# A change to a kernel

A Trainium2 kernel in raw Bass. Each change is traced through the code before it is run; then its result is given, and at the end why.

## The inputs

From the reference program:

~~~python
kernel_name = 'mk_adaln_ffn_d4_seqx_r8_ef7d70'
~~~

The reference program's inputs, by name, type and shape:

~~~text
x: float32 [4, 256, 256]
fside_BxSxS_0: float32 [4, 256, 256]
cond_512: float32 [4, 64]
L0_cond_w: float32 [256]
L0_cond_u: float32 [256]
L0_ffn_router_w: float32 [16, 256]
L0_ffn_w_gate: float32 [16, 256, 176]
L0_ffn_w_up: float32 [16, 256, 176]
L0_ffn_w_down: float32 [16, 176, 256]
L0_ffn_sh_gate: float32 [256, 704]
L0_ffn_sh_up: float32 [256, 704]
L0_ffn_sh_down: float32 [704, 256]
L0_ffn_sh_gate_w: float32 [256, 1]
L1_cond_w: float32 [256]
L1_cond_u: float32 [256]
L1_ffn_W_gate: float32 [16, 256]
L1_ffn_W_qkv: float32 [768, 256]
L2_cond_w: float32 [256]
L2_cond_u: float32 [256]
L2_ffn_weight: bfloat16 [256, 256]
L2_ffn_bias: bfloat16 [256]
L3_cond_w: float32 [256]
L3_cond_u: float32 [256]
L3_ffn_wg: float32 [256, 8]
L3_ffn_w1: float32 [8, 128, 256]
L3_ffn_w2: float32 [8, 256, 128]
~~~

## The kernel

This version passes the check below. Parts that the changes do not touch are left out, as marked.

~~~python
from contextlib import ExitStack
import numpy as np
import concourse.bass as bass
from concourse import mybir
from concourse.alu_op_type import AluOpType as ALU
F32 = mybir.dt.float32
F32R = mybir.dt.float32r
BF16 = mybir.dt.bfloat16
FP8 = mybir.dt.float8e4
ACT = mybir.ActivationFunctionType
AX = mybir.AxisListType
P = 128
LAYERS = 4
B, T, C, TE = 4, 256, 256, 64
N = B * T
CH = C // P
COLS = CH * N
HB = CH * B
PAIR = 2 * T
PAIRS = HB // 2
PAIR_ORDER = (0, 2, 1, 3)
Q4 = 512
TILES = N // P
E0, I_MOE, I_SH, K0 = 16, 176, 704, 4
GATES = E0 + 1
ROWS0 = E0 * I_MOE + I_SH
CHUNKS = -(-ROWS0 // (2 * P)) * 2
WCOLS = 2 * CH * P + C
RAWCOLS = WCOLS + P
HEADS, HD = 16, 16
# ... lines 31 to 34 left out
REP = 4
HROWS = REP * HD
VGAP = 3 * HD
VW = 3 * VGAP + 2 * HD
GROUPS = 6
PCOLS = GROUPS * Q4
BLOCKS = 2 * B
CAP = 30.0
LOW = -3.0e38
def at_least(eng, sem, value):
    if isinstance(value, int) and value <= 0:
        return
    eng.wait_ge(sem, value)
def build(nc, a, out):
    ctx = ExitStack()
    with ctx:
        def sb(name, shape, dt=F32):
            return ctx.enter_context(nc.sbuf_tensor(name, shape, dt))
        def sem(name):
            return ctx.enter_context(nc.semaphore(name))
        bank = [ctx.enter_context(nc.psum_tensor(f"bank{i}", [P, Q4], F32)) for i in range(8)]
        x = sb("x", [P, COLS])
        f = sb("f", [P, COLS])
        mix = sb("mix", [P, LAYERS * COLS])
# ... lines 59 to 75 left out
        EP = E0 + 8
# ... lines 77 to 85 left out
        ident = sb("ident", [P, P])
        identb = sb("identb", [P, P], BF16)
        rw = sb("rw", [P, CH, GATES])
        w1raw = sb("w1raw", [P, CH, 3 * C])
# ... lines 90 to 106 left out
        def sb0(name, shape, dt=F32):
            return own0.enter_context(nc.sbuf_tensor(name, shape, dt))
# ... lines 109 to 113 left out
        df = sb0("df", [P, 2, PAIR])
# ... lines 115 to 126 left out
        def sb1(name, shape, dt=F32):
            return own1.enter_context(nc.sbuf_tensor(name, shape, dt))
# ... lines 129 to 145 left out
        def sb2(name, shape, dt=F32):
            return own2.enter_context(nc.sbuf_tensor(name, shape, dt))
# ... lines 148 to 166 left out
        t_num = sem("t_num")
        d_small = sem("d_small")
# ... lines 169 to 179 left out
        p_den = sem("p_den")
# ... lines 181 to 183 left out
        v_dscan = sem("v_dscan")
        v_nscan = sem("v_nscan")
        v_guard = sem("v_guard")
        v_den = sem("v_den")
        v_mix = sem("v_mix")
        c_sig = sem("c_sig")
        s_ready = sem("s_ready")
# ... lines 191 to 262 left out
        HALF_IT = CHUNKS // 2
        def seq(buf, col, n=T):
            return buf[:, bass.ds(col, n)] if not isinstance(col, int) else buf[:, col:col + n]
        def mixed(l, col, n):
            return mix[:, bass.ds(l * COLS + col, n)]
        def forward(v, l, p, st, den, j):
            src, fw, done = (ek, df, v_dscan) if den else (ekv, nf, v_nscan)
            d = decay_c[:, bass.ds(l * HB + p * 2 + j, 1)].to_broadcast([P, T])
            v.tensor_tensor_scan(out=fw[:, st, j * T:(j + 1) * T], data0=d, data1=src[:, p * PAIR + j * T:p * PAIR + (j + 1) * T],
                                 initial=0.0, op0=ALU.mult, op1=ALU.add).then_inc(done, 1)
        def backward(v, l, p, st, den, j):
            src, bw, done = (ek, db, v_dscan) if den else (ekv, nb, v_nscan)
            d = decay_c[:, bass.ds(l * HB + p * 2 + j, 1)].to_broadcast([P, T - 1])
            data = src[:, p * PAIR + j * T:p * PAIR + (j + 1) * T]
            rev = slice((j + 1) * T - 2, j * T - 1 if j else None, -1)
            v.tensor_tensor_scan(out=bw[:, st, rev], data0=data[:, T - 1:0:-1], data1=d,
                                 initial=0.0, op0=ALU.add, op1=ALU.mult).then_inc(done, 1)
        def scans(v, l, p, st, den):
            for j in range(2):
                forward(v, l, p, st, den, j)
                backward(v, l, p, st, den, j)
        def guard_den(v, st, part):
            cut = slice(part * T, (part + 1) * T)
            v.tensor_scalar(out=df[:, st, cut], in0=df[:, st, cut], scalar1=1e-8, scalar2=None,
                            op0=ALU.max).then_inc(v_guard, 1)
        def invert_den(v, st, part, quarter, k):
            cut = slice(part * T + quarter * P, part * T + (quarter + 1) * P)
            v.wait_ge(v_guard, 2 * k + part + 1)
            v.reciprocal(df[:, st, cut], df[:, st, cut]).then_inc(v_den, 1)
        def finish_mix(v, l, p, st, num):
            for j in range(2):
                cut = slice(j * T, (j + 1) * T)
                v.scalar_tensor_tensor(out=mixed(l, p * PAIR + j * T, T), in0=num[:, cut],
                                       scalar=tmul_c[:, p * 2 + j:p * 2 + j + 1], in1=df[:, st, cut],
                                       op0=ALU.mult, op1=ALU.mult).then_inc(v_mix, 1)
        def pool_dkv(g, l, p, st):
            g.tensor_tensor(out=dkv[:, st, :], in0=mixed(l, p * PAIR, PAIR), in1=f[:, p * PAIR:(p + 1) * PAIR],
                            op=ALU.mult).then_inc(p_dkv, 1)
        def pool_sums(g, l, p, st, k):
            g.wait_ge(v_dscan, 4 * (k + 1))
            g.tensor_tensor(out=df[:, st, :], in0=df[:, st, :], in1=db[:, st, :], op=ALU.add).then_inc(p_dsum, 1)
            g.wait_ge(c_ek, 2)
            g.wait_ge(p_dsum, k + 1)
            g.tensor_tensor(out=df[:, st, :], in0=df[:, st, :], in1=mixed(l, p * PAIR, PAIR), op=ALU.add).then_inc(p_den, 1)
            g.wait_ge(v_nscan, 4 * (k + 1))
            g.tensor_tensor(out=nf[:, st, :], in0=nf[:, st, :], in1=nb[:, st, :], op=ALU.add).then_inc(p_nsum, 1)
            g.wait_ge(p_nsum, k - PAIRS + 1)
            g.tensor_tensor(out=nf[:, st, :], in0=nf[:, st, :], in1=dkv[:, st, :], op=ALU.add).then_inc(p_num, 1)
        def chunk(i):
            return slice(PAIR_ORDER[i] * Q4, (PAIR_ORDER[i] + 1) * Q4)
        def of_batch(buf, b, layer=0):
            return buf[:, layer * COLS:(layer + 1) * COLS].rearrange("p (h n) -> p h n", h=CH)[:, :, b * T:(b + 1) * T]
        def halves(buf):
            return buf.rearrange("p (h n) -> p h n", h=CH)
        def sigmoid_of(c, l, i):
            c.wait_ge(v_x, (i + 1) if l == 1 else 4 + TILES + i + 1)
            c.wait_ge(s_ready, 4 * l + i - 1)
            c.activation(sig[:, i % 2, :], x[:, chunk(i)], ACT.Sigmoid).then_inc(c_sig, 1)
        def high_of(c, l, i):
            c.wait_ge(s_ready, 4 * l + i + 1)
            c.activation(s_hi[:, chunk(i)], s[:, chunk(i)], ACT.Copy).then_inc(c_shi, 1)
        R0 = 33
        R3 = R0 + 9
        ALIST = [[(r, m, nm) for m in range(0, 8, nm) for r in range(2)] for nm in (4, 2)]
        BLIST = [(kc, r, m, nm) for kc, nm in ((0, 2), (1, 4)) for m in range(0, 4, nm) for r in range(2)]
        AHEAD = 3
        ASTEPS = [[[0], [1], [2], [3], [], []], [[0, 1], [2, 3], [4], [5], [6], [7]]]
        EARLY = {5: [(0, gi) for gi in range(4)], 6: [(1, gi) for gi in range(4)], 7: [(1, gi) for gi in range(4, 8)]}
        def a_before(t):
            return sum(len(ALIST[i % 2]) for i in range(t))
        def p_at(buf, k, kc, r, m, nm):
            w = T if kc == 0 else P
            at = (0 if kc == 0 else 8 * T) + (r * 4 + m) * w
            return buf[k % 2][:, at:at + nm * w]
        COND_STEPS = {1: (("add", 0), ("add", 1), ("product", 0), ("product", 1), ("add", 2), ("low", 0),
# ... lines 338 to 340 left out
        def cond_dve(v, l, add):
            for step, i in COND_STEPS[l]:
                if step == "add":
                    add(i)
                elif step == "product":
                    v.wait_ge(c_sig, 4 * l + i + 1)
                    v.wait_ge(v_mix, 8 * l + 8)
                    if l == 3:
                        v.wait_ge(v_xq, 4)
                    v.tensor_tensor(out=s[:, chunk(i)], in0=sig[:, i % 2, :],
                                    in1=mix[:, l * COLS + chunk(i).start:l * COLS + chunk(i).stop], op=ALU.mult).then_inc(s_ready, 1)
                else:
                    v.wait_ge(c_shi, (4 if l == 1 else 8) + i + 1)
# ... lines 354 to 356 left out
        def _(sp):
            sp.dma_start(temb[:, :, :], a["temb"].rearrange("(o b) t -> o b t", o=1).to_broadcast([P, B, TE])).then_inc(d_small, 16)
            sp.dma_start(wcol[:, :, :], a["w"]).then_inc(d_small, 16)
            sp.dma_start(ucol[:, :, :], a["u"]).then_inc(d_small, 16)
            for h in range(CH):
                sp.dma_start(f[:, h * N:(h + 1) * N], a["fT"][h * P:(h + 1) * P, :]).then_inc(d_f[h], 16)
            sp.dma_start(x[:, :], a["xT"].rearrange("(h p) t -> p h t", p=P)).then_inc(d_in, 16)
            sp.dma_start(rw[:, :, :], a["router"].rearrange("(k p) e -> p k e", p=P)).then_inc(d_in, 16)
            for c in range(2):
                sp.dma_start(raw[:, c, :], a["w0"][c, :, :]).then_inc(d_raw[c], 16)
            sp.dma_start(w1raw[:, :, :], a["w1"].rearrange("(k p) n -> p k n", p=P)).then_inc(d_w1, 16)
            sp.dma_start(wg1[:, :, :], a["wg1"].rearrange("(k p) n -> p k n", p=P)).then_inc(d_w1, 16)
            sp.dma_start(w2in[:, :, :], a["w2"].rearrange("(k p) n -> p k n", p=P)).then_inc(d_w23, 16)
# ... lines 370 to 385 left out
            for i, q in enumerate(PAIR_ORDER):
                sp.wait_ge(v_x, 4 + TILES + 4 + i + 1)
                h, th = q // 2, q % 2
                sp.dma_start(out[h * P:(h + 1) * P, th * Q4:(th + 1) * Q4], x[:, q * Q4:(q + 1) * Q4]).then_inc(d_out, 16)
            sp.wait_ge(d_out, 64)
        @block.scalar
        def _(c):
# ... lines 393 to 397 left out
            for h in range(CH):
                cut = slice(h * N, (h + 1) * N)
                c.wait_ge(v_cap, 2 * h + 1)
                c.activation(ek[:, cut], ek[:, cut], ACT.Exp).then_inc(c_ek, 1)
                c.wait_ge(v_cap, 2 * h + 2)
                c.activation(mix[:, cut], mix[:, cut], ACT.Exp).then_inc(c_euk, 1)
            c.wait_ge(d_in, 32)
            for p in PAIR_ORDER:
                cut = slice(p * PAIR, (p + 1) * PAIR)
                c.activation(s[:, cut], x[:, cut], ACT.Sigmoid).then_inc(c_sig, 1)
            for k, p in enumerate(PAIR_ORDER):
                cut = slice(p * PAIR, (p + 1) * PAIR)
                c.wait_ge(s_ready, k + 1)
                c.activation(s_hi[:, cut], s[:, cut], ACT.Copy).then_inc(c_shi, 1)
            c.wait_ge(d_raw[0], 16)
            c.activation(whi[0][:, :], raw[:, 0, :], ACT.Copy).then_inc(c_whi, 1)
            def exp_euk(l):
                c.wait_ge(v_cap, 2 * CH + 2 * l)
                c.activation(mixed(l, 0, COLS), mixed(l, 0, COLS), ACT.Exp).then_inc(c_euk, 1)
# ... lines 417 to 423 left out
            def body(i, first, last):
                for n in range(4):
                    ch, hf = n // 2, n % 2
                    if last and n == 1:
                        c.wait_ge(d_w1, 32)
                        c.activation(wq_hi[:, :, :], w1raw[:, :, 0:C], ACT.Copy).then_inc(c_w1, 1)
                        c.activation(wkv_hi[:, :, :], w1raw[:, :, C:3 * C], ACT.Copy).then_inc(c_w1, 1)
                    c.wait_ge(t_g, 4 * i + n + 1)
                    at_least(c, v_up, 4 * i + n - 1)
                    c.activation(sil[:, hf, :], bank[4][:, :], ACT.Silu).then_inc(c_sil, 1)
                    if first and n == 0:
                        for j in range(2):
                            c.wait_ge(t_rtr, j + 1)
                            c.activation(gate_t[:, j * Q4:(j + 1) * Q4], bank[7 - j][0:2 * GATES, :], ACT.Copy).then_inc(c_gate, 1)
                    if hf == 0 and not (last and ch == 1):
                        at_least(c, t_down, 4 * i + 2 * ch)
                        c.wait_ge(d_raw[1 - ch], 16 * (i + 1 + ch))
                        c.activation(whi[1 - ch][:, :], raw[:, 1 - ch, :], ACT.Copy).then_inc(c_whi, 1)
                    c.wait_ge(v_hid, 4 * i + n + 1)
                    at_least(c, t_down, 4 * i + n - 1)
                    c.activation(hid_hi[:, hf, :], hid[:, hf, :], ACT.Copy).then_inc(c_hhi, 1)
# ... lines 445 to 453 left out
            for n in range(4):
# ... lines 455 to 457 left out
                c.wait_ge(t_qc, n + 1)
                c.activation(qc_hi[:, n % 2, (n // 2) * Q4:(n // 2 + 1) * Q4], bank[5 + n % 2][:, :], ACT.Copy).then_inc(c_qc, 1)
            def key_copy(t):
                c.wait_ge(t_kt, t + 1)
                c.activation(keys_t[:, t * P:(t + 1) * P], bank[6 + t % 2][:, 0:P], ACT.Copy).then_inc(c_kt, 1)
            for t in range(TILES + 3):
# ... lines 464 to 467 left out
                if 1 <= t <= TILES:
                    u = t - 1
                    for j in range(2):
                        c.wait_ge(t_qs, 2 * u + j + 1)
                        c.activation(qs[:, u % 4 * 2 + j, (u // 4) * Q4:(u // 4 + 1) * Q4], bank[2 + j][:, :], ACT.Copy).then_inc(c_qs, 1)
                if t >= 3:
                    key_copy(t - 3)
            def maxima(t):
                c.wait_ge(t_nmx, t + 1)
                at_least(c, d_nmx[t % 2], 32 * (t // 2))
                c.activation(nmx_t[:, t % 2, :], bank[6][0:2 * HEADS, 0:P], ACT.Copy).then_inc(c_nmx, 1)
# ... lines 479 to 489 left out
            for b in range(B):
                c.wait_ge(v_x, 4 + 2 * b + 2)
                c.wait_ge(s_ready, 8 + b - 1)
                c.activation(halves(sig[:, b % 2, :]), of_batch(x, b), ACT.Sigmoid).then_inc(c_sig, 1)
            c.wait_ge(d_w3, 32)
            c.activation(w3a_hi[:, :, :], w3a_raw, ACT.Copy).then_inc(c_w3, 1)
            c.activation(w3b_hi[:, :, :], w3b_raw, ACT.Copy).then_inc(c_w3, 1)
            def layer2_out(i):
                c.wait_ge(t_l2, i + 1)
                at_least(c, v_y2b, i - 1)
                c.activation(y2a[:, i % 2, :], bank[PAIR_ORDER[i]][:, :], ACT.Copy, scale=scale2[:, 0:1]).then_inc(c_y2, 1)
            layer2_out(0)
            layer2_out(1)
            for i in range(4):
                sigmoid_of(c, 3, i)
                if i < 2:
                    layer2_out(i + 2)
                else:
                    high_of(c, 3, i - 2)
            high_of(c, 3, 2)
            high_of(c, 3, 3)
            def hidden3(n):
                c.wait_ge(t_h3, n + 1)
                at_least(c, v_h3, n - ACT3 + 1)
                c.activation(act3[:, n % ACT3, :], bank[4 + n % 2][:, :], ACT.Relu).then_inc(c_act3, 1)
            c.wait_ge(v_r, R3 + 3)
            c.activation(prob[:, :, 0:E3], prob[:, :, 0:E3], ACT.Exp).then_inc(c_r, 1)
            for n in range(LEAD3 - 1):
                hidden3(n)
            for j in range(2):
                c.wait_ge(t_rtr, 2 + j + 1)
                c.activation(gate3_t[:, j * Q4:(j + 1) * Q4], bank[7 - j][0:2 * E3, :], ACT.Copy).then_inc(c_gate, 1)
            hidden3(LEAD3 - 1)
            for n in range(2 * E3):
                if n + LEAD3 < 2 * E3:
                    hidden3(n + LEAD3)
                c.wait_ge(v_h3, n + 1)
                at_least(c, t_d3, n - HID3 + 1)
                c.activation(hid3_hi[:, n % HID3, :], hid3[:, n % HID3, :], ACT.Copy).then_inc(c_h3, 1)
        @block.vector
        def _(v):
            v.wait_ge(d_small, 48)
            v.tensor_reduce(out=tsum[:, :], in_=temb[:, :, :], op=ALU.add, axis=AX.X).then_inc(v_tf, 1)
            v.memset(db[:, :, T - 1::T], 0.0).then_inc(v_zero, 1)
            v.memset(nb[:, :, T - 1::T], 0.0).then_inc(v_zero, 1)
            for h in range(CH):
                cut = slice(h * N, (h + 1) * N)
                v.wait_ge(d_f[h], 16)
                v.tensor_scalar(out=ek[:, cut], in0=f[:, cut], scalar1=CAP, scalar2=None, op0=ALU.min).then_inc(v_cap, 1)
                if h == 0:
                    v.wait_ge(d_small, 48)
                v.tensor_scalar(out=mix[:, cut], in0=f[:, cut], scalar1=ucol[:, 0, h:h + 1], scalar2=CAP,
                                op0=ALU.add, op1=ALU.min).then_inc(v_cap, 1)
            v.wait_ge(c_tf, 1)
            v.tensor_scalar(out=tdecay[:, :], in0=tf[:, :], scalar1=0.5, scalar2=0.5, op0=ALU.mult, op1=ALU.add).then_inc(v_tf, 1)
            for h in range(CH):
                v.tensor_scalar(out=tmul[:, h, :], in0=tf[:, :], scalar1=0.2, scalar2=0.8, op0=ALU.mult, op1=ALU.add).then_inc(v_tf, 1)
            v.wait_ge(c_tf, 3)
            v.wait_ge(v_tf, 4)
            for b in range(B):
                v.tensor_scalar(out=decay[:, :, :, b], in0=wdec[:, :, :], scalar1=tdecay[:, b:b + 1], scalar2=None,
                                op0=ALU.mult).then_inc(v_tf, 1)
            v.wait_ge(v_tf, 8)
            for k in range(PAIRS + 1):
                if k < PAIRS:
                    p = PAIR_ORDER[k]
                    v.wait_ge(c_ek, p // 2 + 1)
                    if k >= 2:
                        v.wait_ge(t_num, k - 1)
                    scans(v, 0, p, k % 2, True)
                    v.wait_ge(p_ekv, k + 1)
                    scans(v, 0, p, k % 2, False)
                if k >= 1:
                    p = PAIR_ORDER[k - 1]
                    v.wait_ge(p_den, k)
                    for part in range(2):
                        guard_den(v, (k - 1) % 2, part)
                    for part in range(2):
                        for quarter in range(2):
                            invert_den(v, (k - 1) % 2, part, quarter, k - 1)
                    v.wait_ge(v_den, 4 * k)
                    v.wait_ge(t_num, k)
                    finish_mix(v, 0, p, (k - 1) % 2, bank[(k - 1) % 2])
                    cut = slice(p * PAIR, (p + 1) * PAIR)
                    v.wait_ge(v_mix, 2 * k)
                    v.wait_ge(c_sig, k)
                    v.tensor_tensor(out=s[:, cut], in0=s[:, cut], in1=mix[:, cut], op=ALU.mult).then_inc(s_ready, 1)
            for l in range(1, LAYERS):
                for h in range(CH):
                    cut = slice(h * N, (h + 1) * N)
                    v.tensor_scalar(out=mix[:, l * COLS + h * N:l * COLS + (h + 1) * N], in0=f[:, cut],
                                    scalar1=ucol[:, l, h:h + 1], scalar2=CAP, op0=ALU.add, op1=ALU.min).then_inc(v_cap, 1)
            v.wait_ge(c_shi, PAIRS)
            v.tensor_tensor(out=s_lo[:, COLS - PAIR:COLS], in0=s[:, COLS - PAIR:COLS], in1=s_hi[:, COLS - PAIR:COLS].bitcast(F32),
                            op=ALU.subtract).then_inc(v_slo, 1)
            v.wait_ge(t_rout, 1)
            lg = bank[7][:, :].rearrange("p (t e) -> p t e", t=TILES)[:, :, 0:E0]
            v.tensor_reduce(out=rmax[:, :], in_=lg, op=ALU.max, axis=AX.X).then_inc(v_r, 1)
            v.wait_ge(v_r, 1)
            v.tensor_tensor(out=prob[:, :, 0:E0], in0=lg, in1=rmax[:, :].unsqueeze(2).to_broadcast([P, TILES, E0]),
                            op=ALU.subtract).then_inc(v_r, 1)
            v.memset(prob[:, :, E0:EP], -1.0).then_inc(v_r, 1)
            v.wait_ge(c_r, 1)
            v.tensor_reduce(out=rsum[:, :], in_=prob[:, :, 0:E0], op=ALU.add, axis=AX.X).then_inc(v_r, 1)
            v.wait_ge(v_r, 4)
            v.reciprocal(rsum[:, :], rsum[:, :]).then_inc(v_r, 1)
            v.wait_ge(v_r, 5)
            v.tensor_tensor(out=prob[:, :, 0:E0], in0=prob[:, :, 0:E0],
                            in1=rsum[:, :].unsqueeze(2).to_broadcast([P, TILES, E0]), op=ALU.mult).then_inc(v_r, 1)
            v.wait_ge(v_r, 6)
            W = E0 + 8 - K0
            for t in range(TILES):
                v.max(out=top8[:, t, :], in_=prob[:, t, 0:W]).then_inc(v_r, 1)
            v.wait_ge(v_r, 14)
            v.memset(top8[:, :, K0:8], -1.0).then_inc(v_r, 1)
            v.wait_ge(v_r, 15)
            for t in range(TILES):
                v.match_replace(out=repl[:, t, 0:W], in_to_replace=top8[:, t, :], in_values=prob[:, t, 0:W],
                                imm_value=-2.0).then_inc(v_r, 1)
            v.tensor_reduce(out=rsum[:, :], in_=top8[:, :, 0:K0], op=ALU.add, axis=AX.X).then_inc(v_r, 1)
            v.wait_ge(v_r, 24)
            v.tensor_scalar(out=rsum[:, :], in0=rsum[:, :], scalar1=1e-9, scalar2=None, op0=ALU.max).then_inc(v_r, 1)
            v.tensor_tensor(out=repl[:, :, 0:E0], in0=repl[:, :, 0:E0], in1=prob[:, :, 0:E0], op=ALU.not_equal).then_inc(v_r, 1)
            v.wait_ge(v_r, 26)
            v.reciprocal(rsum[:, :], rsum[:, :]).then_inc(v_r, 1)
            v.tensor_tensor(out=prob[:, :, 0:E0], in0=prob[:, :, 0:E0], in1=repl[:, :, 0:E0], op=ALU.mult).then_inc(v_r, 1)
            v.wait_ge(c_r, 2)
            v.tensor_scalar(out=rsg[:, :], in0=rsg[:, :], scalar1=1.0, scalar2=None, op0=ALU.add).then_inc(v_r, 1)
            v.wait_ge(v_r, 29)
            v.tensor_tensor(out=gates[:, :, 0:E0], in0=prob[:, :, 0:E0],
                            in1=rsum[:, :].unsqueeze(2).to_broadcast([P, TILES, E0]), op=ALU.mult).then_inc(v_r, 1)
            v.reciprocal(gates[:, :, E0], rsg[:, :]).then_inc(v_r, 1)
            v.wait_ge(v_r, 31)
            v.tensor_copy(gsplit[:, :, 0, :], gates[:, :, :]).then_inc(v_r, 1)
# ... lines 624 to 626 left out
            def body(i, wkv):
                l, p, k = wkv if wkv else (0, 0, 0)
                st = p % 2
                for n in range(4):
                    ch, hf = n // 2, n % 2
                    v.wait_ge(t_u, 4 * i + n + 1)
                    v.wait_ge(c_sil, 4 * i + n + 1)
                    v.tensor_tensor(out=up[:, :], in0=bank[5][:, :], in1=sil[:, hf, :], op=ALU.mult).then_inc(v_up, 1)
                    if wkv and n < 2:
                        forward(v, l, p, st, n == 0, 0)
                    elif wkv:
                        if n == 2:
                            v.wait_ge(p_den, k + 1)
                        guard_den(v, st, n - 2)
                    v.wait_ge(t_cb, 4 * i + n + 1)
                    v.wait_ge(v_up, 4 * i + n + 1)
                    v.tensor_tensor(out=hid[:, hf, :], in0=bank[6][:, :], in1=up[:, :], op=ALU.mult).then_inc(v_hid, 1)
                    if wkv and n < 2:
                        backward(v, l, p, st, n == 0, 0)
                    elif wkv:
                        invert_den(v, st, n - 2, 0, k)
                    v.wait_ge(c_hhi, 4 * i + n + 1)
                    at_least(v, t_down, 4 * i + n - 1)
                    v.tensor_tensor(out=hid_lo[:, hf, :], in0=hid[:, hf, :], in1=hid_hi[:, hf, :].bitcast(F32),
                                    op=ALU.subtract).then_inc(v_hlo, 1)
                    if wkv and n < 2:
                        forward(v, l, p, st, n == 0, 1)
                        backward(v, l, p, st, n == 0, 1)
                    elif wkv:
                        invert_den(v, st, n - 2, 1, k)
                    if wkv and n == 3:
                        v.wait_ge(v_den, 4 * (k + 1))
                        v.wait_ge(p_num, k - PAIRS + 1)
                        finish_mix(v, l, p, st, nf[:, st, :])
            body(0, None)
# ... lines 662 to 666 left out
            def add_experts(i):
                v.wait_ge(t_down, 4 * HALF_IT - (1 if i < 2 else 0))
                v.tensor_tensor(out=x[:, chunk(i)], in0=bank[PAIR_ORDER[i]][:, :], in1=x[:, chunk(i)], op=ALU.add).then_inc(v_x, 1)
            cond_dve(v, 1, add_experts)
            def queries_low(n):
                cut = slice((n // 2) * Q4, (n // 2 + 1) * Q4)
                v.wait_ge(c_qc, n + 1)
                v.tensor_tensor(out=qc_lo[:, n % 2, cut], in0=bank[5 + n % 2][:, :], in1=qc_hi[:, n % 2, cut].bitcast(F32),
                                op=ALU.subtract).then_inc(v_qc, 1)
# ... lines 676 to 678 left out
            lg = bank[4][:, :].rearrange("p (t e) -> p t e", t=TILES)[:, :, 0:HEADS]
            v.tensor_reduce(out=rmax[:, :], in_=lg, op=ALU.max, axis=AX.X).then_inc(v_r, 1)
            v.wait_ge(v_r, R0 + 1)
            v.tensor_tensor(out=prob[:, :, 0:HEADS], in0=lg, in1=rmax[:, :].unsqueeze(2).to_broadcast([P, TILES, HEADS]),
# ... lines 683 to 686 left out
            v.wait_ge(v_r, R0 + 4)
            v.reciprocal(rsum[:, :], rsum[:, :]).then_inc(v_r, 1)
            v.wait_ge(v_r, R0 + 5)
            v.tensor_tensor(out=prob[:, :, 0:HEADS], in0=prob[:, :, 0:HEADS],
                            in1=rsum[:, :].unsqueeze(2).to_broadcast([P, TILES, HEADS]), op=ALU.mult).then_inc(v_r, 1)
            v.wait_ge(v_r, R0 + 6)
            v.tensor_reduce(out=rmax[:, :], in_=prob[:, :, 0:HEADS], op=ALU.max, axis=AX.X).then_inc(v_r, 1)
            v.memset(top8[:, :, 1:8], -1.0).then_inc(v_r, 1)
            v.wait_ge(v_r, R0 + 8)
# ... lines 696 to 707 left out
            def maxima_of(t, gi):
                r, m, nm = ALIST[t % 2][gi]
                v.wait_ge(t_a, a_before(t) + gi + 1)
                v.tensor_reduce(out=nmax[:, t % 2, r, m:m + nm], in_=bank[4 + r][:, :].rearrange("p (m k) -> p m k", m=nm),
                                op=ALU.max, axis=AX.X, negate=True).then_inc(v_nmax, 1)
            def maxima_parts(t):
                v.wait_ge(v_nmax, a_before(t + 1))
                at_least(v, t_nmx, t - 1)
                v.tensor_copy(nmx[:, t % 2, :, 0, :], nmax[:, t % 2, :, :]).then_inc(v_nmx, 1)
                v.wait_ge(v_nmx, 2 * t + 1)
                v.tensor_tensor(out=nmx[:, t % 2, :, 1, :], in0=nmax[:, t % 2, :, :], in1=nmx[:, t % 2, :, 0, :].bitcast(F32),
                                op=ALU.subtract).then_inc(v_nmx, 1)
            for t in range(TILES):
# ... lines 721 to 732 left out
                v.tensor_scalar(out=vals[:, t, VGAP:VGAP + HD], in0=kv1[:, u, 1, :], scalar1=rmax[:, t:t + 1], scalar2=None,
                                op0=ALU.mult).then_inc(v_val, 1)
                v.wait_ge(v_kst, 2 * t + 1)
                v.tensor_tensor(out=kst[:, u, :, 1, :], in0=kv1[:, u, 0, :].unsqueeze(1).to_broadcast([P, 2, HD]),
                                in1=kst[:, u, :, 0, :].bitcast(F32), op=ALU.subtract).then_inc(v_kst, 1)
            def block_end(k, step):
# ... lines 739 to 743 left out
                if step % 2 == 0:
                    v.reciprocal(rden[:, cols], acc[P // 2:P, cols]).then_inc(v_rden, 1)
                else:
                    v.wait_ge(v_rden, 2 * k + j + 1)
                    v.tensor_tensor(out=yt[j * P // 2:(j + 1) * P // 2, k % 2, :], in0=acc[0:P // 2, cols],
                                    in1=rden[:, cols], op=ALU.mult).then_inc(v_y, 1)
                if step == 3:
                    cut = slice((k % 2) * N + (k // 2) * T, (k % 2) * N + (k // 2 + 1) * T)
                    v.wait_ge(v_y, 2 * k + 2)
                    v.tensor_tensor(out=x[:, cut], in0=yt[:, k % 2, :], in1=x[:, cut], op=ALU.add).then_inc(v_x, 1)
            def peak_of(b):
                v.wait_ge(c_sig, 8 + b + 1)
                v.wait_ge(v_mix, 24)
                if b == B - 1:
                    v.tensor_tensor(out=of_batch(s, b), in0=halves(sig[:, b % 2, :]), in1=of_batch(mix, b, 2), op=ALU.mult).then_inc(s_ready, 1)
                v.wait_ge(s_ready, 8 + b + 1)
                v.tensor_reduce(out=peak[:, CH * b:CH * (b + 1)], in_=of_batch(s, b), op=ALU.max, axis=AX.X,
                                apply_absolute_value=True).then_inc(v_peak, 1)
            v.wait_ge(d_w23, 48)
            for k in range(CH):
                v.tensor_reduce(out=peak[:, CH * B + k:CH * B + k + 1], in_=w2in[:, k, :], op=ALU.max, axis=AX.X,
                                apply_absolute_value=True).then_inc(v_wpeak, 1)
            v.wait_ge(v_wpeak, CH)
            v.tensor_reduce(out=peak2[:, 1:2], in_=peak[:, CH * B:CH * B + CH], op=ALU.max, axis=AX.X).then_inc(v_wpeak, 1)
            v.tensor_copy(b2[:, :], b2in[:, :]).then_inc(v_wq2, 1)
            for gi in range(len(ALIST[0])):
                maxima_of(AHEAD - 1, gi)
            maxima_parts(AHEAD - 1)
            v.wait_ge(p_peak, 1)
            v.tensor_scalar(out=peakall[:, 1:2], in0=peakall[:, 1:2], scalar1=1e-6, scalar2=None, op0=ALU.max).then_inc(v_wpeak, 1)
            v.wait_ge(v_wpeak, CH + 2)
            v.reciprocal(peakinv[:, 1:2], peakall[:, 1:2]).then_inc(v_wpeak, 1)
            v.wait_ge(v_wpeak, CH + 3)
            v.tensor_scalar(out=w2q[:, :, :], in0=w2in[:, :, :], scalar1=peakinv[:, 1:2], scalar2=None,
                            op0=ALU.mult, saturate=False).then_inc(v_wq2, 1)
            for k in range(BLOCKS + 2):
                for gi in range(GROUPS):
# ... lines 781 to 792 left out
            v.wait_ge(v_peak, 4)
            v.tensor_reduce(out=peak2[:, 0:1], in_=peak[:, 0:CH * B], op=ALU.max, axis=AX.X).then_inc(v_peak, 1)
            v.wait_ge(p_peak, 2)
            v.tensor_scalar(out=peakall[:, 0:1], in0=peakall[:, 0:1], scalar1=1e-6, scalar2=None, op0=ALU.max).then_inc(v_peak, 1)
            v.wait_ge(v_peak, 6)
            v.reciprocal(peakinv[:, 0:1], peakall[:, 0:1]).then_inc(v_peak, 1)
            v.tensor_tensor(out=scale2[:, :], in0=peakall[:, 0:1], in1=peakall[:, 1:2], op=ALU.mult).then_inc(v_peak, 1)
            v.wait_ge(v_peak, 8)
            for i in range(4):
                v.tensor_scalar(out=xq[:, chunk(i)], in0=s[:, chunk(i)], scalar1=peakinv[:, 0:1], scalar2=None,
                                op0=ALU.mult, saturate=False).then_inc(v_xq, 1)
            def add_layer2(i):
                v.wait_ge(c_y2, i + 1)
                v.tensor_scalar(out=y2b[:, i % 2, :], in0=y2a[:, i % 2, :], scalar1=b2[:, PAIR_ORDER[i] // 2:PAIR_ORDER[i] // 2 + 1],
                                scalar2=None, op0=ALU.add).then_inc(v_y2b, 1)
                v.wait_ge(v_y2b, i + 1)
                v.tensor_tensor(out=x[:, chunk(i)], in0=x[:, chunk(i)], in1=y2b[:, i % 2, :], op=ALU.add).then_inc(v_x, 1)
            cond_dve(v, 3, add_layer2)
            v.memset(prob[:, :, E3:E3 + 4], LOW).then_inc(v_r, 1)
# ... lines 812 to 815 left out
            for t in range(TILES):
                v.max(out=top8[:, t, :], in_=prob[:, t, 0:E3 + 4]).then_inc(v_k1, 1)
            v.wait_ge(v_k1, 2 * TILES + 1)
            v.tensor_copy(rmax[:, :], top8[:, :, 0]).then_inc(v_k1, 1)
# ... lines 820 to 829 left out
            v.wait_ge(c_r, 4)
            v.tensor_tensor(out=prob[:, :, 0:E3], in0=prob[:, :, 0:E3], in1=repl[:, :, 0:E3], op=ALU.mult).then_inc(v_r, 1)
            v.wait_ge(v_r, R3 + 4)
            v.tensor_reduce(out=rsum[:, :], in_=prob[:, :, 0:E3], op=ALU.add, axis=AX.X).then_inc(v_r, 1)
            v.wait_ge(v_r, R3 + 5)
            v.reciprocal(rsum[:, :], rsum[:, :]).then_inc(v_r, 1)
            v.wait_ge(v_r, R3 + 6)
            v.tensor_tensor(out=prob[:, :, 0:E3], in0=prob[:, :, 0:E3],
                            in1=rsum[:, :].unsqueeze(2).to_broadcast([P, TILES, E3]), op=ALU.mult).then_inc(v_r, 1)
            v.wait_ge(v_r, R3 + 7)
            v.tensor_scalar(out=gates[:, :, 0:E3], in0=prob[:, :, 0:E3], scalar1=1.0, scalar2=None, op0=ALU.add).then_inc(v_r, 1)
            v.wait_ge(v_r, R3 + 8)
            v.tensor_tensor(out=gates[:, :, 0:E3], in0=gates[:, :, 0:E3], in1=prob[:, :, 0:E3], op=ALU.subtract).then_inc(v_r, 1)
            v.wait_ge(v_r, R3 + 9)
            v.tensor_tensor(out=gates[:, :, 0:E3], in0=gates[:, :, 0:E3], in1=repl[:, :, 0:E3], op=ALU.mult).then_inc(v_r, 1)
            v.wait_ge(v_r, R3 + 10)
            v.tensor_copy(gsplit3[:, :, 0, :], gates[:, :, 0:E3]).then_inc(v_r, 1)
# ... lines 847 to 849 left out
            for n in range(2 * E3):
                v.wait_ge(c_act3, n + 1)
                v.wait_ge(t_cb3, n + 1)
                v.tensor_tensor(out=hid3[:, n % HID3, :], in0=bank[6 + n % 2][:, :], in1=act3[:, n % ACT3, :], op=ALU.mult).then_inc(v_h3, 1)
                v.wait_ge(c_h3, n + 1)
                at_least(v, t_d3, n - HID3 + 1)
                v.tensor_tensor(out=hid3_lo[:, n % HID3, :], in0=hid3[:, n % HID3, :], in1=hid3_hi[:, n % HID3, :].bitcast(F32),
                                op=ALU.subtract).then_inc(v_h3lo, 1)
            for i in range(4):
                v.wait_ge(t_d3, 2 * E3 - (1 if i < 2 else 0))
                v.tensor_tensor(out=x[:, chunk(i)], in0=bank[PAIR_ORDER[i]][:, :], in1=x[:, chunk(i)], op=ALU.add).then_inc(v_x, 1)
        @block.gpsimd
        def _(g):
            g.memset(ident[:, :], 0.0).then_inc(p_id, 1)
            g.wait_ge(p_id, 1)
            g.affine_select(out=ident[:, :], in_=ident[:, :], compare_op=ALU.not_equal, fill=1.0, base=0,
                            pattern=[[-1, P]], channel_multiplier=1).then_inc(p_id, 1)
            for k, p in enumerate(PAIR_ORDER):
                cut = slice(p * PAIR, (p + 1) * PAIR)
                g.wait_ge(c_ek, p // 2 + 1)
                g.tensor_tensor(out=ekv[:, cut], in0=ek[:, cut], in1=f[:, cut], op=ALU.mult).then_inc(p_ekv, 1)
                g.wait_ge(c_euk, p // 2 + 1)
                at_least(g, t_num, k - 1)
                pool_dkv(g, 0, p, k % 2)
                g.wait_ge(v_dscan, 4 * (k + 1))
                g.tensor_tensor(out=df[:, k % 2, :], in0=df[:, k % 2, :], in1=db[:, k % 2, :], op=ALU.add).then_inc(p_dsum, 1)
                g.wait_ge(p_dsum, k + 1)
                g.tensor_tensor(out=df[:, k % 2, :], in0=df[:, k % 2, :], in1=mix[:, cut], op=ALU.add).then_inc(p_den, 1)
            for k, p in enumerate(PAIR_ORDER[:-1]):
                cut = slice(p * PAIR, (p + 1) * PAIR)
                g.wait_ge(c_shi, k + 1)
                g.tensor_tensor(out=s_lo[:, cut], in0=s[:, cut], in1=s_hi[:, cut].bitcast(F32), op=ALU.subtract).then_inc(p_slo, 1)
            g.dma_start(spread[:, :, :, :], a["spread"]).then_inc(d_spread, 16)
            def split(c, slot, done, loads):
                g.wait_ge(d_raw[slot], 16 * loads)
                g.wait_ge(c_whi, c + 1)
                at_least(g, t_down, done)
                g.tensor_tensor(out=wlo[slot][:, :], in0=raw[:, slot, 0:WCOLS], in1=whi[slot][:, 0:WCOLS].bitcast(F32),
                                op=ALU.subtract).then_inc(p_wlo, 1)
            split(0, 0, 0, 1)
            def body(i, wkv, last=False):
                if wkv:
                    l, p, k = wkv
                    g.wait_ge(v_mix, 2 * k - 2)
                    pool_dkv(g, l, p, p % 2)
                split(2 * i + 1, 1, 4 * i, i + 1)
                if last:
                    g.wait_ge(c_w1, 1)
                    g.tensor_tensor(out=wq_lo[:, :, :], in0=w1raw[:, :, 0:C], in1=wq_hi[:, :, :].bitcast(F32),
                                    op=ALU.subtract).then_inc(p_w1, 1)
                    g.wait_ge(c_w1, 2)
                    g.tensor_tensor(out=wkv_lo[:, :, :], in0=w1raw[:, :, C:3 * C], in1=wkv_hi[:, :, :].bitcast(F32),
                                    op=ALU.subtract).then_inc(p_w1, 1)
                if wkv:
                    pool_sums(g, l, p, p % 2, k)
                if not last:
                    split(2 * i + 2, 0, 4 * i + 2, i + 2)
# ... lines 907 to 913 left out
            g.wait_ge(v_x, 4)
            g.tensor_copy(identb[:, :], ident[:, :]).then_inc(p_const, 1)
            g.memset(negmask[:, :], 0.0).then_inc(p_id, 1)
            g.wait_ge(p_id, 3)
# ... lines 918 to 925 left out
            for t in range(TILES):
# ... lines 927 to 930 left out
                g.tensor_tensor(out=kv4, in0=kv4,
                                in1=repl[:, t, 0:HEADS].unsqueeze(1).unsqueeze(3).to_broadcast([P, 2, HEADS, HD]),
                                op=ALU.mult).then_inc(p_kv, 1)
            g.wait_ge(v_wpeak, CH + 1)
            g.partition_all_reduce(peakall[:, 1:2], peak2[:, 1:2], channels=P, reduce_op=bass.bass_isa.ReduceOp.max).then_inc(p_peak, 1)
            for i in range(BLOCKS * GROUPS):
                kc, r, m, nm = BLIST[i % GROUPS]
# ... lines 938 to 941 left out
            for b in range(B - 1):
                g.wait_ge(c_sig, 8 + b + 1)
                g.wait_ge(v_mix, 24)
                g.tensor_tensor(out=of_batch(s, b), in0=halves(sig[:, b % 2, :]), in1=of_batch(mix, b, 2), op=ALU.mult).then_inc(s_ready, 1)
            g.wait_ge(v_peak, 5)
            g.partition_all_reduce(peakall[:, 0:1], peak2[:, 0:1], channels=P, reduce_op=bass.bass_isa.ReduceOp.max).then_inc(p_peak, 1)
            g.dma_start(sel3[:, :, :], a["sel3"]).then_inc(d_sel3, 16)
            g.wait_ge(c_w3, 1)
# ... lines 950 to 953 left out
        def _(t):
# ... lines 955 to 957 left out
            for k in range(PAIRS + 1):
                if k < PAIRS:
# ... lines 960 to 963 left out
                    mm(bank[k % 2][:, :], ident[:, :], nf[:, k % 2, :], start=False, stop=False)
                    mm(bank[k % 2][:, :], ident[:, :], nb[:, k % 2, :], start=False, stop=True).then_inc(t_num, 1)
                if k in (PAIRS - 1, PAIRS):
                    t.wait_ge(s_ready, 2 if k < PAIRS else 4)
                    t.wait_ge(d_in, 32)
                    for i in range(4 * (k - PAIRS + 1), 4 * (k - PAIRS + 2)):
# ... lines 970 to 974 left out
            t.wait_ge(v_slo, 1)
            def down(slot, hf, n_done, first, last):
                t.wait_ge(c_hhi, n_done)
                t.wait_ge(v_hlo, n_done)
                for ch in range(CH):
                    cols = slice(2 * CH * P + ch * P, 2 * CH * P + (ch + 1) * P)
                    o = bank[2 * ch + hf][:, :]
                    mm(o, whi[slot][:, cols], hid_hi[:, hf, :], start=first, stop=False)
                    mm(o, whi[slot][:, cols], hid_lo[:, hf, :], start=False, stop=False)
                    m = mm(o, wlo[slot][:, cols], hid_hi[:, hf, :], start=False, stop=last)
                m.then_inc(t_down, 1)
            def body(i, first, final=False):
                for n in range(4):
                    ch, hf = n // 2, n % 2
                    if hf == 0:
                        t.wait_ge(c_whi, 2 * i + ch + 1)
                        t.wait_ge(p_wlo, 2 * i + ch + 1)
                    for part, (bk, free, done) in enumerate(((4, c_sil, t_g), (5, v_up, t_u))):
                        at_least(t, free, 4 * i + n)
                        for k in range(CH):
                            w = slice((k * 2 + part) * P, (k * 2 + part + 1) * P)
                            r = slice(k * N + hf * Q4, k * N + (hf + 1) * Q4)
                            mm(bank[bk][:, :], whi[ch][:, w], s_hi[:, r], start=(k == 0), stop=False)
                            mm(bank[bk][:, :], whi[ch][:, w], s_lo[:, r], start=False, stop=False)
                            m = mm(bank[bk][:, :], wlo[ch][:, w], s_hi[:, r], start=False, stop=(k == CH - 1))
                        m.then_inc(done, 1)
                    if first and n == 0:
                        t.wait_ge(v_r, R0)
                        for j in range(2):
                            for q in range(4):
                                last = nc.tensor.transpose(bank[7 - j][0:2 * GATES, q * P:(q + 1) * P],
                                                           gsplit[:, 4 * j + q, :, :].rearrange("p a e -> p (a e)").bitcast(F32),
                                                           ident[:, :])
                            last.then_inc(t_rtr, 1)
                        t.wait_ge(c_gate, 2)
                    at_least(t, v_hid, 4 * i + n)
                    mm(bank[6][:, :], whi[ch][0:2 * GATES, WCOLS:RAWCOLS], gate_t[:, hf * Q4:(hf + 1) * Q4],
                       start=True, stop=True).then_inc(t_cb, 1)
                    if not (first and n == 0):
                        down((ch - 1 + hf) % 2, 1 - hf, 4 * i + n, first and n in (1, 2), final and n == 3)
            body(0, True)
            with t.Fori(1, HALF_IT - 1) as i:
                body(i, False)
            body(HALF_IT - 1, False, True)
            down(1, 1, 4 * HALF_IT, False, True)
            def router(bk, w, width, n_s, j):
                t.wait_ge(s_ready, n_s - 2 * (1 - j))
                r = bank[bk][:, :].rearrange("p (t e) -> p t e", t=TILES)
                for i in range(4 * j, 4 * j + 4):
                    for k in range(CH):
                        m = mm(r[:, i, 0:width], s[:, k * N + i * P:k * N + (i + 1) * P], w[:, k, :],
                               start=(k == 0), stop=(k == CH - 1))
                if j == 1:
                    m.then_inc(t_rout, 1)
            def key_rows(i):
                t.wait_ge(v_kst, 2 * i + 2)
                at_least(t, c_kt, i - 1)
                nc.tensor.transpose(bank[6 + i % 2][:, 0:P], kst[:, i % 2, :, :, :].rearrange("p r a d -> p (r a d)").bitcast(F32),
                                    ident[:, :]).then_inc(t_kt, 1)
            t.wait_ge(d_w1, 32)
            router(4, wg1, HEADS, 8, 0)
            t.wait_ge(c_w1, 2)
            t.wait_ge(p_w1, 2)
            for n in range(4):
                if n == 2:
                    router(4, wg1, HEADS, 8, 1)
                t.wait_ge(v_slo, 1 + 2 * (n // 2 + 1))
                at_least(t, v_qc, n - 1)
                w = slice((n % 2) * P, (n % 2 + 1) * P)
                for k in range(CH):
                    r = slice(k * N + (n // 2) * Q4, k * N + (n // 2 + 1) * Q4)
                    mm(bank[5 + n % 2][:, :], wq_hi[:, k, w], s_hi[:, r], start=(k == 0), stop=False)
                    mm(bank[5 + n % 2][:, :], wq_hi[:, k, w], s_lo[:, r], start=False, stop=False)
                    last = mm(bank[5 + n % 2][:, :], wq_lo[:, k, w], s_hi[:, r], start=False, stop=(k == CH - 1))
                last.then_inc(t_qc, 1)
            t.wait_ge(d_spread, 16)
            def scores_for_maxima(i, gi):
                r, m0, nm = ALIST[i % 2][gi]
                kw = P * (i % 2 + 1)
                bk = bank[4 + r][:, :].rearrange("p (m k) -> p m k", m=nm)
                at_least(t, v_nmax, a_before(i) + gi - 1)
                mm(bk[:, :, kw - P:kw], identb[:, :], negmask[:, :].unsqueeze(1).to_broadcast([P, nm, P]),
                   start=True, stop=False, skip_group_check=True)
                rows = slice(r * HROWS, (r + 1) * HROWS)
                for m in range(m0, m0 + nm):
                    last = mm(bk[:, m - m0, :], qs[rows, m, i * P:(i + 1) * P], keys_t[rows, (i // 2) * T:(i // 2) * T + kw],
                              start=False, stop=(m == m0 + nm - 1), skip_group_check=True)
                last.then_inc(t_a, 1)
            for i in range(TILES + 2):
                if i < TILES:
                    at_least(t, c_kv, i - 1)
                    for k in range(CH):
                        r = slice(k * N + i * P, k * N + (i + 1) * P)
                        mm(bank[i % 2][:, :], s_hi[:, r], wkv_hi[:, k, :], start=(k == 0), stop=False)
                        mm(bank[i % 2][:, :], s_lo[:, r], wkv_hi[:, k, :], start=False, stop=False)
                        last = mm(bank[i % 2][:, :], s_hi[:, r], wkv_lo[:, k, :], start=False, stop=(k == CH - 1))
                    last.then_inc(t_kv, 1)
                if i == 1:
                    t.wait_ge(v_qc, 4)
                if 1 <= i <= TILES:
                    for j in range(2):
                        m = (i - 1) % 4 * 2 + j
                        cols = slice(((i - 1) // 4) * Q4, ((i - 1) // 4 + 1) * Q4)
                        at_least(t, c_qs, 2 * (i - 2) + j + 1 if i >= 2 else 0)
                        mm(bank[2 + j][:, :], spread[:, 0, m % 4, :], qc_hi[:, m // 4, cols], start=True, stop=False)
                        mm(bank[2 + j][:, :], spread[:, 1, m % 4, :], qc_lo[:, m // 4, cols], start=False, stop=True).then_inc(t_qs, 1)
                if i >= 2:
                    key_rows(i - 2)
# ... lines 1083 to 1092 left out
            def maxima_rows(i):
                t.wait_ge(v_nmx, 2 * i + 2)
                at_least(t, c_nmx, i)
                nc.tensor.transpose(bank[6][0:2 * HEADS, 0:P], nmx[:, i % 2, :, :, :].rearrange("p r a m -> p (r a m)").bitcast(F32),
                                    ident[:, :]).then_inc(t_nmx, 1)
            def scores(g):
                k = g // GROUPS
                kc, r, m, nm = BLIST[g % GROUPS]
                m0 = (k % 2) * 4 + m
                at = (k // 2) * T
                rows = slice(r * HROWS, (r + 1) * HROWS)
                at_least(t, c_p, g - 1)
                mm(bank[2 + g % 2][:, :].rearrange("p (m q) -> p m q", m=nm), keys_t[rows, at + kc * P:at + (kc + 1) * P],
                   qs[rows, m0:m0 + nm, at + kc * P:at + T], start=True, stop=True).then_inc(t_b, 1)
            def times_values(k, part):
                jobs = [(0, 0), (1, 0), (1, 1), (1, 2), (1, 3), (0, 1), (0, 2), (0, 3)]
                if part == 0:
# ... lines 1110 to 1150 left out
            def hidden3(n):
                e, hf = n // 2, n % 2
                at_least(t, c_act3, n - 1)
                for k in range(CH):
                    w = slice(e * H3, (e + 1) * H3)
                    r = slice(k * N + hf * Q4, k * N + (hf + 1) * Q4)
                    mm(bank[4 + hf][:, :], w3a_hi[:, k, w], s_hi[:, r], start=(k == 0), stop=False)
                    mm(bank[4 + hf][:, :], w3a_hi[:, k, w], s_lo[:, r], start=False, stop=False)
                    m = mm(bank[4 + hf][:, :], w3a_lo[:, k, w], s_hi[:, r], start=False, stop=(k == CH - 1))
                m.then_inc(t_h3, 1)
# ... lines 1161 to 1174 left out
            def down3(n):
                t.wait_ge(c_h3, n + 1)
                t.wait_ge(v_h3lo, n + 1)
                e, hf = n // 2, n % 2
                for ch in range(CH):
                    cols = slice(ch * P, (ch + 1) * P)
                    o = bank[2 * ch + hf][:, :]
                    mm(o, w3b_hi[:, e, cols], hid3_hi[:, n % HID3, :], start=(e == 0), stop=False)
                    mm(o, w3b_hi[:, e, cols], hid3_lo[:, n % HID3, :], start=False, stop=False)
                    m = mm(o, w3b_lo[:, e, cols], hid3_hi[:, n % HID3, :], start=False, stop=(e == E3 - 1))
                m.then_inc(t_d3, 1)
            for n in range(2 * E3):
# ... lines 1187 to 1189 left out
                at_least(t, v_h3, n - 1)
                mm(bank[6 + hf][:, :], sel3[:, e, :], gate3_t[:, hf * Q4:(hf + 1) * Q4], start=True, stop=True).then_inc(t_cb3, 1)
                if n >= 2:
                    down3(n - 2)
            down3(2 * E3 - 2)
            down3(2 * E3 - 1)
OUT_SHAPE = (B, T, C)
def lay_out(np_, inputs):
# ... lines 1198 to 1203 left out
    def rows(e, sh):
        w = np_.zeros((C, CHUNKS * P), np_.float32)
        w[:, :E0 * I_MOE] = e.transpose(1, 0, 2).reshape(C, E0 * I_MOE)
        w[:, E0 * I_MOE:ROWS0] = sh
        return w.reshape(CH, P, CHUNKS, P)
# ... lines 1209 to 1236 left out
    a["sel3"] = np_.ascontiguousarray(np_.tile(np_.repeat(np_.eye(E3, dtype=np_.float32)[:, :, None], P, axis=2), (2, 1, 1)))
    return a
def kernel(**inputs):
    import numpy as _np
    import concourse.bacc as _bacc
    from concourse.bass_utils import run_bass_kernel_spmd as _run
    nc = _bacc.Bacc("TRN2", target_bir_lowering=False, num_devices=1)
    arrays = lay_out(_np, inputs)
    aps = {k: nc.dram_tensor("in_" + k, v.shape, mybir.dt.from_np(v.dtype), kind="ExternalInput").ap() for k, v in arrays.items()}
    res = nc.dram_tensor("res", (C, N), F32, kind="ExternalOutput").ap()
    build(nc, aps, res)
    r = _run(nc, [{"in_" + k: v for k, v in arrays.items()}], core_ids=[0])
    return _np.ascontiguousarray(r.results[0]["res"].T).reshape(OUT_SHAPE)
~~~

## The check

Each version is built for the chip and then run in the instruction-level simulator with its race detector on. The run must end, and the outputs must be finite and agree with the reference within bounds. A version can fail by a data race, a semaphore race, a deadlock, NaN or inf, wrong values, a read of memory that it has not written, or a refusal by the build. The simulator fills memory that was never written with NaN and refuses most reads of bytes that still belong to an earlier tile. The race detector takes semaphore waits and drains, with what follows from them, as order. Queue order serves between TensorE's matmuls and transposes, except in the row-tile case below; on another engine it does not order a compute instruction's write after an earlier compute instruction's read, whatever the distance. It also counts as data races, when nothing orders them, two engines on one PSUM bank and 32-partition quadrant, reads included; two matmuls from different row tiles of one tiling mode into one bank and quadrant; and two Pool instructions in which different Q7 cores both read or both write the same 16 partitions, the cores being counted from each operand's start partition. A wait on an engine's compute instruction covers its earlier compute instructions. Most reads of SBUF or PSUM bytes last written under another tensor's name are refused, padding included.

## Change 1, to the kernel above

~~~diff
--- before.py
+++ after.py
@@ -532,14 +532,13 @@
             v.tensor_reduce(out=tsum[:, :], in_=temb[:, :, :], op=ALU.add, axis=AX.X).then_inc(v_tf, 1)
             v.memset(db[:, :, T - 1::T], 0.0).then_inc(v_zero, 1)
             v.memset(nb[:, :, T - 1::T], 0.0).then_inc(v_zero, 1)
-            for h in range(CH):
+            def cap(h):
                 cut = slice(h * N, (h + 1) * N)
                 v.wait_ge(d_f[h], 16)
                 v.tensor_scalar(out=ek[:, cut], in0=f[:, cut], scalar1=CAP, scalar2=None, op0=ALU.min).then_inc(v_cap, 1)
-                if h == 0:
-                    v.wait_ge(d_small, 48)
                 v.tensor_scalar(out=mix[:, cut], in0=f[:, cut], scalar1=ucol[:, 0, h:h + 1], scalar2=CAP,
                                 op0=ALU.add, op1=ALU.min).then_inc(v_cap, 1)
+            cap(0)
             v.wait_ge(c_tf, 1)
             v.tensor_scalar(out=tdecay[:, :], in0=tf[:, :], scalar1=0.5, scalar2=0.5, op0=ALU.mult, op1=ALU.add).then_inc(v_tf, 1)
             for h in range(CH):
@@ -550,30 +549,38 @@
                 v.tensor_scalar(out=decay[:, :, :, b], in0=wdec[:, :, :], scalar1=tdecay[:, b:b + 1], scalar2=None,
                                 op0=ALU.mult).then_inc(v_tf, 1)
             v.wait_ge(v_tf, 8)
+            def product(k):
+                cut = chunk(k)
+                v.wait_ge(v_mix, 2 * k + 2)
+                v.wait_ge(c_sig, k + 1)
+                v.tensor_tensor(out=s[:, cut], in0=s[:, cut], in1=mix[:, cut], op=ALU.mult).then_inc(s_ready, 1)
             for k in range(PAIRS + 1):
+                st = (k - 1) % 2
                 if k < PAIRS:
                     p = PAIR_ORDER[k]
                     v.wait_ge(c_ek, p // 2 + 1)
                     if k >= 2:
                         v.wait_ge(t_num, k - 1)
+                        v.wait_ge(v_mix, 2 * (k - 1))
                     scans(v, 0, p, k % 2, True)
+                    if k == 0:
+                        cap(1)
+                if k >= 1:
+                    v.wait_ge(p_den, k)
+                    v.tensor_scalar(out=df[:, st, :], in0=df[:, st, :], scalar1=1e-8, scalar2=None, op0=ALU.max).then_inc(v_guard, 2)
+                if k < PAIRS:
                     v.wait_ge(p_ekv, k + 1)
                     scans(v, 0, p, k % 2, False)
                 if k >= 1:
-                    p = PAIR_ORDER[k - 1]
-                    v.wait_ge(p_den, k)
-                    for part in range(2):
-                        guard_den(v, (k - 1) % 2, part)
-                    for part in range(2):
-                        for quarter in range(2):
-                            invert_den(v, (k - 1) % 2, part, quarter, k - 1)
+                    v.wait_ge(v_guard, 2 * k)
+                    v.reciprocal(df[:, st, :], df[:, st, :]).then_inc(v_den, 4)
+                if k >= 2:
+                    product(k - 2)
+                if k >= 1:
                     v.wait_ge(v_den, 4 * k)
                     v.wait_ge(t_num, k)
-                    finish_mix(v, 0, p, (k - 1) % 2, bank[(k - 1) % 2])
-                    cut = slice(p * PAIR, (p + 1) * PAIR)
-                    v.wait_ge(v_mix, 2 * k)
-                    v.wait_ge(c_sig, k)
-                    v.tensor_tensor(out=s[:, cut], in0=s[:, cut], in1=mix[:, cut], op=ALU.mult).then_inc(s_ready, 1)
+                    finish_mix(v, 0, PAIR_ORDER[k - 1], st, bank[st])
+            product(PAIRS - 1)
             for l in range(1, LAYERS):
                 for h in range(CH):
                     cut = slice(h * N, (h + 1) * N)
@@ -1017,6 +1024,9 @@
                 body(i, False)
             body(HALF_IT - 1, False, True)
             down(1, 1, 4 * HALF_IT, False, True)
+            def keep_warm(bk, count):
+                for _ in range(count):
+                    mm(bank[bk][:, :], ident[:, :], w1raw[:, 0, 0:Q4], start=True, stop=True)
             def router(bk, w, width, n_s, j):
                 t.wait_ge(s_ready, n_s - 2 * (1 - j))
                 r = bank[bk][:, :].rearrange("p (t e) -> p t e", t=TILES)
@@ -1032,6 +1042,7 @@
                 nc.tensor.transpose(bank[6 + i % 2][:, 0:P], kst[:, i % 2, :, :, :].rearrange("p r a d -> p (r a d)").bitcast(F32),
                                     ident[:, :]).then_inc(t_kt, 1)
             t.wait_ge(d_w1, 32)
+            keep_warm(7, 2)
             router(4, wg1, HEADS, 8, 0)
             t.wait_ge(c_w1, 2)
             t.wait_ge(p_w1, 2)
~~~

### Trace

1. Hunks in order.
 - Vector start: the capping loop becomes `cap(h)`, touching `ek`, `mix`, `v_cap`. One `d_small` wait goes, and only `cap(0)` is issued there.
 - Pair loop: `product(k)` is new (`s`, `s_ready`). `v_mix` is awaited before the den scans at k>=2, and `cap(1)` follows the first den scans. The guard becomes one instruction (`v_guard` +2) and the reciprocal one instruction (`v_den` +4). Products trail by one trip.
 - Tensor: `keep_warm` is defined.
 - Tensor: `keep_warm(7, 2)` writes bank 7 from `ident` and `w1raw[:, 0, 0:Q4]`, after `t.wait_ge(d_w1, 32)`.

2. Removed `d_small` wait: is `ucol` loaded before `cap(0)` reads it? Vector's first line is `v.wait_ge(d_small, 48)`, which counts all three loads at 16 each. That closes it for every later `ucol` read.

3. Can moving `cap(1)` cause a deadlock? Scalar runs ek exp h=0 (v_cap 1), euk h=0 (v_cap 2), then ek h=1 (v_cap 3). Vector reaches `cap(1)` after decay (c_tf 3, v_tf 8) and the k=0 den scans (c_ek 1).
 - These need only `cap(0)`. The scalar lines that raise `c_tf` are left out, but stand before its exp loop, so they come ahead of its printed `v_cap` waits.
 - Pool's k=0 work needs c_ek 1, c_euk 1 and v_dscan 4. At k=1 it needs c_ek 2, which follows `cap(1)`; vector's own c_ek 2 wait is at k=1, after `cap(1)`. No cycle is present.

4. Does `cap(1)` overwrite anything live? It writes `ek` and `mix` columns 1024 to 2047 of layer 0. The k=0 scans read pair 0 (columns 0 to 511), and scalar's h=0 exps and pool's k=0 products stay below 1024. Both `cap(1)` writes are the first to their bytes, and the h=1 exps wait v_cap 3 and 4, still issued in the same order.

5. Trip k=1 by hand: den scans into slot 1. p_den >= 1, then the guard on `df[:,0,:]` takes v_guard to 2. p_ekv >= 2, num scans into slot 1. v_guard >= 2, the reciprocal takes v_den to 4. v_den >= 4, t_num >= 1, then `finish_mix` for pair 0 from bank 0, v_mix to 2. The read-after-write links guard to reciprocal to mix each carry a semaphore, as the Trainium skill's Vector page requires on one engine.

6. Trip k=2: den scans rewrite `df[:,0]` and `db[:,0]`. Could they overtake the k=1 `finish_mix` read of `df`? `product(0)` and its v_mix wait have moved later, but the added `v.wait_ge(v_mix, 2 * (k - 1))` demands 2, which both pair-0 instructions supply. Pool's reads of `db[:,0]` are covered by p_den 1, awaited in trip 1. The num scans rewrite `nf[:,0]` and `nb[:,0]`, last read by TensorE's group 0; t_num 1 covers that.
 - Then p_den 2, guard of slot 1 (v_guard 4), reciprocal (v_den 8), `product(0)` on v_mix 2 and c_sig 1, t_num 2, and `finish_mix` pair 2 from bank 1, v_mix 4.

7. Trip k=3 asks t_num 2 and v_mix 4 before slot 1 is rewritten; p_den 2 was awaited in trip 2. `product(1)` makes s_ready 2. Trip k=4 has st=1: p_den 4, v_guard 8, v_den 16, `product(2)` on v_mix 6, t_num 4, last mix v_mix 8. `product(3)` waits v_mix 8 and c_sig 4, giving s_ready 4.

8. TensorE against the delayed products: at its k=3 it issues group 3 with t_num 4, then waits s_ready 2. Vector gives s_ready 2 in trip 3, needing v_mix 4 and c_sig 2 and no router result. At TensorE k=4 it waits s_ready 4; `product(3)` needs t_num 4, already issued. The bank-reuse wait in the left-out lines is unchanged; a v_mix threshold 2(k-1), or even s_ready k-1, would be met before vector needs t_num k+1. Router columns for s_ready 2 are chunks 0 and 2, exactly products 0 and 1.

9. Scalar: all four sigmoids are queued ahead of its s_ready waits, so `product` cannot wait on a blocked scalar. `product(k)` uses `chunk(k)`, the same 512 columns as the old cut, since Q4 = PAIR = 512.

10. Does the guard or mix race with pool? Pool's last touch of `df` and `mix` for pair k is the instruction raising p_den k+1, which also covers its earlier dkv read of `mix`. Vector awaits that before the guard, hence before `finish_mix`.

11. Counts carried into layer 1: v_guard 8, v_den 16, v_mix 8, v_cap 4, same as before. `invert_den` with k=4 waits 2*4+part+1 = 9 or 10. The first layer-1 `forward` rewrites `df`; the last layer-0 reader was closed by `product(3)`'s v_mix 8 wait.

12. Are increments of 2 and 4 legal? The Trainium skill's overview lists compute semaphores as incrementing by 1, which leaves some doubt. Every wait uses >= with totals that match, and no printed line shows the builder refusing a larger amount; a small risk remains.

13. `keep_warm`: operands are F32, as in the existing `mm` of `ident` with the scan outputs. `w1raw` is [128, 2, 768], so 0:512 is in bounds and one bank wide. It was loaded under its own name and d_w1 is 32. `ident` was used before.

14. Bank 7 readers in the printed lines: vector's router reads precede v_r 33, and TensorE waited `t.wait_ge(v_r, R0)`. Scalar's gate copy of bank 7 is covered by `t.wait_ge(c_gate, 2)`. Printed body work uses banks 0 to 6. Next on bank 7 is `key_rows(1)`, a TensorE transpose in queue order, full 128 rows in both, so no row-tile clash. Its result overwrites all columns scalar reads. Bank 4, used by the neighbouring router, is untouched.

15. Weighing: no fault was found. The riskiest new access is the k>=2 den scans rewriting `df` while `finish_mix` may still read it, closed by `v.wait_ge(v_mix, 2 * (k - 1))`. The remaining doubt is the larger increments and the left-out waits. The forecast is a pass.

Verdict before the run: it passes the check (chance of passing: 88 in 100).

### Result

The version passed the check.

## Why change 1 passed

A near version failed with a data race:

~~~text
RaceCondition: Single-core race (core 0)
WRITE(df) without proper synchronization with prior op READ(df) which is DVE instruction #33, but this WRITE is only synchronized with DVE instructions through #32.
Prior Instruction I-729 : DVE TensorScalarPtr wait:S[t_num]>=1 out=[dt.float32@mix_set:[[8192, 128], [1, 256]]] in=[dt.float32@bank0_set:[[512, 128], [1, 256]], dt.float32@tmul_set:[[8, 128], [1, 1]], dt.float32@df_set:[[1024, 128], [1, 256]]] op0=AluOpType.mult reverse0=False op1=AluOpType.mult reverse1=False apply_transpose=False is_tensor_scalar_addr=False is_scalar_tensor_tensor=True is_tensor_tensor_scan=False negate_second_output=False  update:S[v_mix]++1
[cut]
~~~

From that version to this one:

~~~diff
--- before.py
+++ after.py
@@ -533,12 +533,11 @@
             v.memset(db[:, :, T - 1::T], 0.0).then_inc(v_zero, 1)
             v.memset(nb[:, :, T - 1::T], 0.0).then_inc(v_zero, 1)
-            for h in range(CH):
+            def cap(h):
                 cut = slice(h * N, (h + 1) * N)
                 v.wait_ge(d_f[h], 16)
                 v.tensor_scalar(out=ek[:, cut], in0=f[:, cut], scalar1=CAP, scalar2=None, op0=ALU.min).then_inc(v_cap, 1)
-                if h == 0:
-                    v.wait_ge(d_small, 48)
                 v.tensor_scalar(out=mix[:, cut], in0=f[:, cut], scalar1=ucol[:, 0, h:h + 1], scalar2=CAP,
                                 op0=ALU.add, op1=ALU.min).then_inc(v_cap, 1)
+            cap(0)
             v.wait_ge(c_tf, 1)
             v.tensor_scalar(out=tdecay[:, :], in0=tf[:, :], scalar1=0.5, scalar2=0.5, op0=ALU.mult, op1=ALU.add).then_inc(v_tf, 1)
@@ -563,5 +562,8 @@
                     if k >= 2:
                         v.wait_ge(t_num, k - 1)
+                        v.wait_ge(v_mix, 2 * (k - 1))
                     scans(v, 0, p, k % 2, True)
+                    if k == 0:
+                        cap(1)
                 if k >= 1:
                     v.wait_ge(p_den, k)
@@ -1023,4 +1025,7 @@
             body(HALF_IT - 1, False, True)
             down(1, 1, 4 * HALF_IT, False, True)
+            def keep_warm(bk, count):
+                for _ in range(count):
+                    mm(bank[bk][:, :], ident[:, :], w1raw[:, 0, 0:Q4], start=True, stop=True)
             def router(bk, w, width, n_s, j):
                 t.wait_ge(s_ready, n_s - 2 * (1 - j))
@@ -1038,4 +1043,5 @@
                                     ident[:, :]).then_inc(t_kt, 1)
             t.wait_ge(d_w1, 32)
+            keep_warm(7, 2)
             router(4, wg1, HEADS, 8, 0)
             t.wait_ge(c_w1, 2)
~~~

Slot reuse of `df` is the place that could most easily break. At k=2 the den scans rewrite `df[:, 0, :]`, which pair 0's `finish_mix` read at the end of trip 1. The original kernel issued `v.wait_ge(v_mix, 2 * k)` before its product in the same trip, so that read was closed before the next scans. With products trailing, `product(0)` waits for `v_mix` 2 only in trip 2, after those scans.

The passing version adds `v.wait_ge(v_mix, 2 * (k - 1))` before `scans(v, 0, p, k % 2, True)`: 2 at k=2, 4 at k=3. Both halves of the slot's previous `finish_mix` must then have completed.

The near version lacks that line. Its message names the prior read as DVE instruction #33, waiting `t_num` >= 1, reading `bank0_set` and `df_set` and raising `v_mix`: the k=1 `finish_mix`. The write is synchronized only through #32, so it misses this read. The writer's own line is cut; it is likely the first k=2 forward scan. The deciding rule is the check's: off TensorE, queue order does not order a compute instruction's write after an earlier compute instruction's read. The wait on `t_num` covers TensorE and says nothing about vector's own read.

The trace in hindsight. Step 6 decided it: it asked whether the scans could overtake the `finish_mix` read and closed that with the added wait, the line the near version lacked.

Step 14 has one false statement, "Printed body work uses banks 0 to 6": the first body's transposes write `bank[7 - j]`, which is bank 7 at j=0. The same step's `t.wait_ge(c_gate, 2)` covers its reader, so the conclusion stands.

Step 12's doubt is settled for build and simulator: increments of 2 and 4 were accepted. On a chip they are not run. Step 3 (the lines raising `c_tf`) and step 8 (the bank-reuse wait) rested on left-out lines; the pass shows no deadlock or race there in the simulator.

To carry over. When a consumer is delayed by a trip in a double-buffered loop, list the waits that move with it and check whether one also guarded a slot's rewrite against an earlier read on the same Vector queue.
